# A change to a kernel

A Trainium2 kernel in Tile. Each change is traced through the code before it is run; then its result is given, and at the end why.

## The inputs

From the reference program:

~~~python
kernel_name = 'mk_hybrid_d1_jaxref_r8_64bb93'
~~~

The reference program's inputs, by name, type and shape:

~~~text
L0_attn_a_x: float32 [8, 512, 128]
L0_attn_a_Wq: float32 [128, 128]
L0_attn_a_Wk: float32 [128, 128]
L0_attn_a_Wv: float32 [128, 128]
L0_attn_a_Wb: float32 [16, 128]
L0_attn_a_Wo: float32 [128, 128]
L0_attn_a_conv_q: float32 [128, 4]
L0_attn_a_conv_k: float32 [128, 4]
L0_attn_a_conv_v: float32 [128, 4]
L0_attn_a_o_norm_w: float32 [8]
L0_attn_b_Wq: float32 [128, 128]
L0_attn_b_Wk: float32 [128, 128]
L0_attn_b_Wv: float32 [128, 128]
L0_attn_b_Wo: float32 [128, 128]
L0_attn_b_bo: float32 [128]
L0_ffn_Wg: float32 [128, 8]
L0_ffn_W1: float32 [8, 128, 256]
L0_ffn_W2: float32 [8, 256, 128]
~~~

## The kernel

This version passes the check below. Parts that the changes do not touch are left out, as marked.

~~~python
import math
import re
from contextlib import ExitStack
import concourse.bass as bass
import concourse.tile as tile
from concourse import mybir
from concourse.masks import make_identity
from concourse._compat import with_exitstack
F32 = mybir.dt.float32
BF16 = mybir.dt.bfloat16
I32 = mybir.dt.int32
AF = mybir.ActivationFunctionType
ALU = mybir.AluOpType
AX = mybir.AxisListType
PSUM = bass.MemoryType.PSUM
DRAM = bass.MemoryType.DRAM
P = 128
NH = 16
HD = 8
NB = 8
CH = 64
HB = 4
NE = 8
NF = 256
V1 = HD + 1
TK = 4
SUB = 4
# ... lines 28 to 30 left out
AHEAD_BY = 3
GENERAL = 5
SETS = 3
BUSY = 0.7
TURNED = {"f0": 1, "g0": 1, "f7": 1, "g7": 1}
QUERIES_ON_POOL = ()
ELU_ON_POOL = ()
CORRECTED_ON_POOL = tuple(range(8))
TAPS_ON_PE = 4
SUMS_ON_PE = ()
WHOLE_SUMS = True
# ... lines 42 to 48 stand in the diff
DIRECT = ()
STATS_ON_DVE = ()
PREPARED_ON_POOL = ()
HIDDEN = 3
KEPT_ON_DVE = ()
AHEAD_OF = 0
PLANS = 4
LANDS = 3.4
X_LANDS = 5.0
SWITCH = 0.3
MODE = 0.14
DEPENDENT = 0.07
PENALTY = True
WA_LANDS = 3.4
SLICES = (0, 4, 16)
ROOTS_SOON = (0, 1, 2)
PASSES = ((1, 0.0, {}), (1, 0.1, {}))
FAVOURED = {
    ("b", 0): 365, ("b", 3): 20, ("b", 4): 25, ("b", 5): -8, ("b", 6): -10, ("b", 7): -22, ("b", 7.5): 10,
    ("beside",): -5,
    ("ending",): 4,
    ("f", 0): -43, ("f", 1): 17, ("f", 2): -3, ("f", 3): -3, ("f", 4): -3, ("f", 5): 15, ("f", 6): 309, ("f",
# ... lines 71 to 88 left out
def after(engine):
# ... lines 90 to 93 left out
    at = None
# ... lines 95 to 97 left out
        self.state, self.key, self.part, self.steps = state, key, part, steps
        self.on = None
        self.done = self.spawned = 0
class Weaver:
# ... lines 102 to 106 left out
        self.now, self.on, self.lag = 0.0, None, 0.0
# ... lines 108 to 111 left out
    def took(self, engine, us, lag=0.1, table=None, lands=0.0):
        free = self.clock.get(engine, 0.0)
        if engine == "PE":
            if table != self.mode:
                self.mode = table
                free += MODE
        elif table and served(table, self.table) != self.table:
            self.table = served(table, self.table)
            free += 1.3
        start = max(free, self.now + after(engine) if engine == self.on else self.seen())
        start = snapped(start)
        self.clock[engine] = start + us
        step = self.stream.key, self.stream.done
        self.steps.append((engine, us, table, self.waited(engine), step, start))
        self.stream.done += 1
        self.now, self.on, self.lag = start + us + lands, engine, lag
        self.since, self.causes = self.now, [(len(self.steps) - 1, lands, lag, engine)]
    def waited(self, engine=None):
# ... lines 130 to 135 left out
    def overlaps(self, us):
        self.clock["PE"] -= us
        self.now -= us
# ... lines 139 to 151 left out
        for i, us, lag, on in self.causes + [(i, us, 0.0, None) for i, us in causes]:
# ... lines 153 to 156 left out
    def state(self):
        return self.now, self.on, self.lag, self.since, self.causes
    def spawn(self, steps, part=None):
        ended = Event()
        def run():
            yield from steps
            ended.at, ended.causes = self.seen(), self.waited()
        of = self.stream
        self.live.append(Stream(self.state(), (*of.key, of.spawned), part or of.part, run()))
        of.spawned += 1
        return ended
    def run(self):
# ... lines 169 to 180 left out
        while self.live:
# ... lines 182 to 186 left out
            if one.on == "PE" and self.waiting:
                self.waiting(starts[one] - self.clock.get("PE", 0.0))
# ... lines 189 to 205 left out
    def before_end(self):
# ... lines 207 to 214 left out
        while able:
            one = max(able, key=lambda i: (snapped(min(due[i], free[self.steps[i][0]])), self.steps[i][5], i))
            able.remove(one)
            engine, us, _, causes, step, _ = self.steps[one]
# ... lines 219 to 226 left out
class Slots:
    def __init__(self, weaver, pool, shape, key, n, held=None):
        self.weaver, self.pool, self.shape, self.key, self.held = weaver, pool, shape, key, held
# ... lines 230 to 233 left out
    def take(self, name):
        while not self.free:
            yield self.freed
        at, i = min(self.free)
        self.free.remove((at, i))
        self.weaver.joins(at, self.causes[i])
        if self.held:
            t = self.held[i]
        else:
            t = self.pool.tile(self.shape, F32, tag=f"{self.key}{i}", name=f"{self.key}_{name}")
        self.taken[id(t)] = t, i
        return t
    def need(self, n):
        while len(self.free) < n:
            yield self.freed
    def give(self, t):
        _, i = self.taken.pop(id(t))
        self.free.append((self.weaver.seen(), i))
        self.causes[i] = self.freed.causes = self.weaver.waited()
        self.freed.at = self.weaver.seen()
        self.freed = Event()
class Shape:
# ... lines 256 to 264 left out
    def rearrange(self, pattern, **sizes):
        old, new = (
            [part.strip("()").split() for part in re.findall(r"\(.*?\)|\w+", side)]
            for side in pattern.split("->")
        )
        for parts, n in zip(old, self.shape):
            known = math.prod(sizes[p] for p in parts if p in sizes)
            sizes.update({p: n // known for p in parts if p not in sizes})
        return Shape(math.prod(sizes[p] for p in parts) for parts in new)
    def unsqueeze(self, at):
        return Shape(self.shape[:at] + (1,) + self.shape[at:])
    def to_broadcast(self, shape):
        return Shape(shape)
class Quiet:
    def tile(self, shape, *args, **kw):
        return Shape(shape)
# ... lines 281 to 292 left out
        self.weaver, self.engine, self.key = weaver, engine, key
# ... lines 294 to 300 left out
def free_size(ap):
    n = 1
    for d in ap.shape[1:]:
        n *= d
    return n
def duration(key, op, args, kw):
    if op == "dma_start":
        return key, 0.4, 0.0, None, LANDS
    if key == "PE":
        mode = args[0].shape[0], args[2 if op == "matmul" else 1].shape[0]
        mode = None if mode == (P, P) else mode
        if op == "transpose":
            return key, 0.115, 0.2
        return key, max(free_size(args[2]) * 1.68e-3, 0.225), 0.2, mode
    out = args[0] if args else kw["out"]
    n = free_size(out)
    if op == "tensor_reduce":
        n = free_size(args[1])
# ... lines 319 to 330 stand in the diff
        return key, 0.2, 0.0
    return key, 0.12 + n * 1.04e-3, 0.0
@with_exitstack
# ... lines 334 to 336 left out
        weaver = Weaver(chains, {})
# ... lines 338 to 344 left out
        for _ in range(n):
# ... lines 346 to 366 left out
):
    nc = tc.nc
    B, T, D = x.shape
    NCH = T // CH
    ND = NH * HD
    const = ctx.enter_context(tc.tile_pool(name="const", bufs=1))
    dram = ctx.enter_context(tc.tile_pool(name="dram", bufs=2, space=DRAM))
    xp = ctx.enter_context(tc.tile_pool(name="xp", bufs=LEAD + 2))
    work = ctx.enter_context(tc.tile_pool(name="work", bufs=1))
    small = ctx.enter_context(tc.tile_pool(name="small", bufs=1))
    pair = ctx.enter_context(tc.tile_pool(name="pair", bufs=2))
    slots = ctx.enter_context(tc.tile_pool(name="slots", bufs=1))
    ps = ctx.enter_context(tc.tile_pool(name="ps", bufs=1, space=PSUM))
    factors = ps.tile([P, 2, 2, SUB, TK, HD], F32, name="factors")
    spawn = weaver.spawn
    pe = Timed(weaver, nc.tensor, "PE")
# ... lines 383 to 399 left out
    weaver.table = "sqrt"
# ... lines 401 to 408 left out
    ident = const.tile([P, P], F32, name="ident")
# ... lines 410 to 413 left out
    tri = const.tile([P, P], F32, name="tri")
# ... lines 415 to 425 left out
    nc.gpsimd.affine_select(
        out=hmask, in_=hmask, compare_op=ALU.is_ge, fill=0.0, base=HD - 1,
        pattern=[[HD, NH], [0, V1]], channel_multiplier=-1,
    )
    heads = const.tile([P, 32], F32, name="heads")
    nc.gpsimd.memset(heads, 0.0)
    nc.gpsimd.tensor_copy(heads[:, 0:NH], hmask[:, :, HD])
    wbeta = const.tile([P, 32], F32, name="wbeta")
    nc.gpsimd.memset(wbeta, 0.0)
    nc.gpsimd.tensor_copy(wbeta[:, 0:NH], wa[:, 3 * D :])
    rank = const.tile([P, HB, NE], F32, name="rank")
    for e in range(NE):
        nc.vector.memset(rank[:, :, e : e + 1], float(NE - e))
    mhalf = const.tile([P, HB], F32, name="mhalf")
    nc.gpsimd.memset(mhalf, -0.5)
# ... lines 441 to 447 stand in the diff
    nc.gpsimd.memset(late, 0.0)
    halo = const.tile([P, 3, NB, 3], F32, name="halo")
    nc.gpsimd.memset(halo, 0.0)
    sbd = const.tile([P, NB, NH, V1], F32, name="sbd")
# ... lines 452 to 457 stand in the diff
    long_banks = held_in(7 - GENERAL, [P, 512], "y", ps)
    ys = held_in(4, [P, NB, CH], "y")
    narrows = held_in(2, [P, P], "narrow")
    cvs = held_in(2, [P, NB, CH + 3], "cv")
    sts = held_in(3, [P, SUB + 1, HD, HD], "st")
    terms_ = held_in(2, [P, SUB, HD, HD, TK + 1], "terms")
    kts = held_in(2, [P, SUB, HD, TK], "kt")
    pjs = held_in(2, [P, SUB, TK, HD, V1], "pj")
    pos = held_in(1, [P, TK, SUB, HD, HD], "po")
    mns = held_in(1, [P, 4 * D], "mn")
# ... lines 468 to 474 stand in the diff
    hTs = held_in(HIDDEN, [P, HB * P], "hT")
    xns = held_in(LANES + 1, [P, HB, D], "xn")
    ms = [held_in(2, [P, HB, D], f"m{i}") for i in range(SETS)]
    wts = held_in(ROWS, [P, 2 * NF], "wt")
    sets = Slots(weaver, None, None, "set", SETS, list(range(SETS)))
    def loading_later_weights():
        for w, by in ((wb, b_wT), (wob, b_woT), (bob, b_bo.to_broadcast([P, D]))):
# ... lines 482 to 484 left out
        for e in range(NE):
            for to, by in [(slice(0, NF), f_w1[e])] + [
                (slice(NF + f * D, NF + (f + 1) * D), f_w2[e, f * P : (f + 1) * P, :]) for f in range(2)
# ... lines 488 to 493 left out
    def weights_of_taps():
        for s in (1, 2, 0):
            if s == 1:
                weaver.goes_on(WA_LANDS)
            pt = yield from banks.take(f"wa_{s}")
# ... lines 499 to 506 left out
            pt = yield from banks.take(f"wc_{s}")
# ... lines 508 to 515 left out
    def centred(w, n, name):
        pt = yield from banks.take(f"cw_{name}")
# ... lines 518 to 526 left out
    def fire(*key):
        fired(*key).at, fired(*key).causes = weaver.seen(), weaver.waited()
# ... lines 529 to 531 left out
    def layer_norm(xt, name, tag):
        mean = small.tile([P, HB], F32, tag="mean" + tag, name=f"mean_{name}")
        for j in range(HB):
            yield "ACT"
            act.activation(
                squares, xt[:, j, :], AF.Identity, scale=-(float(D) ** -1.5),
                accum_out=mean[:, j : j + 1],
            )
        ss = small.tile([P, HB], F32, tag="ss" + tag, name=f"ss_{name}")
        for j in range(HB):
            yield "ACT"
            act.activation(
                squares, xt[:, j, :], AF.Square, bias=mean[:, j : j + 1], scale=float(D) ** -0.5,
                accum_out=ss[:, j : j + 1],
            )
        rs = small.tile([P, 2, HB], F32, tag="rs" + tag, name=f"rs_{name}")
# ... lines 548 to 554 stand in the diff
        for j in range(HB):
            yield "ACT"
            act.activation(
                xn[:, j, :], xt[:, j, :], AF.Identity, bias=rs[:, 1, j : j + 1],
                scale=rs[:, 0, j : j + 1],
            )
        return xn
    def first_layer_norm(xt):
        seen = small.tile([P, HB, 6], F32, tag="seen", name="seen")
        mv = small.tile([P, HB, 2], F32, tag="mv", name="mv")
        yield "DVE"
        for j in range(HB):
            yield "DVE"
            dve.bn_stats(seen[:, j], xt[:, j, :])
# ... lines 569 to 579 left out
        for j in range(HB):
            yield "DVE"
            dve.tensor_scalar(
                xn[:, j, :], xt[:, j, :], mv[:, j, 0:1], rs[:, j : j + 1], ALU.subtract, ALU.mult
            )
        return xn
    def inverse_deviation(xt, mean, name, tag, rs=None):
        nb = xt.shape[1]
        ss = small.tile([P, HB], F32, tag="ss" + tag, name=f"ss_{name}")[:, 0:nb]
        for j in range(nb):
            yield "ACT"
            act.activation(
                squares, xt[:, j, :], AF.Square, bias=mean[:, j : j + 1], scale=float(D) ** -0.5,
                accum_out=ss[:, j : j + 1],
            )
        if rs is None:
            rs = small.tile([P, HB], F32, tag="rs" + tag, name=f"rs_{name}")[:, 0:nb]
# ... lines 597 to 603 stand in the diff
            pe.matmul(
                out[32 * g : 32 * (g + 1), 0:P], w, src[:, g * P : (g + 1) * P], start=True, stop=True
            )
            if g:
                weaver.overlaps(0.185)
    def halves(out, w, src):
        for g in range(4):
            pe.matmul(
                out[32 * g : 32 * (g + 1), 0:P], w, src[:, g : NB : 4], start=True, stop=True
            )
            if g:
                weaver.overlaps(0.185)
    def transposed(src, dst, name, n=None):
        n = n or src.shape[1]
        pt = yield from banks.take(f"pt_{name}")
# ... lines 619 to 626 left out
    NS = CH // TK
    ready = {}
    def prepare(c):
# ... lines 630 to 633 left out
        xt = xp.tile([P, HB, D], F32, tag="x", name=f"x_{n}")
# ... lines 635 to 641 left out
        xnT = work.tile([P, NB, CH + 3], F32, tag="xnTa", name=f"xnT_{n}")
        pt = yield from banks.take(f"pt_{n}")
# ... lines 644 to 654 left out
        y_of, of = {}, {}
        def taken():
# ... lines 657 to 660 left out
            of["qk"] = pair.tile([P, 2, HD, CH], F32, tag="qk", name=f"qk_{c}", bufs=1)
            of["vv"] = pair.tile([P, HD, CH], F32, tag="vv", name=f"vv_{c}", bufs=1)
            of["be"] = pair.tile([P, CH], F32, tag="be", name=f"be_{c}", bufs=1)
            of["kq"] = pair.tile([P, 2, CH, HD], F32, tag="kq", name=f"kq_{c}", bufs=AHEAD_BY)
# ... lines 665 to 667 left out
            of["nrm"] = pair.tile([P, 2, CH], F32, tag="nrm", name=f"nrm_{c}", bufs=AHEAD_BY)
            of["qks"] = pair.tile([P, TK, NS], F32, tag="qk0", name=f"qk0_{c}", bufs=AHEAD_BY)
# ... lines 670 to 685 left out
        def norms_of(s, y):
# ... lines 687 to 693 left out
            yield "POOL" if CLAMP_ON_POOL else "DVE"
# ... lines 695 to 698 left out
        def near_norms(s, k):
            nrm = of["nrm"]
            flat = of["sq"][s].rearrange("p t d -> p (t d)")
            yield "ACT"
            act.activation(flat, k.rearrange("p d t -> p (d t)"), AF.Square)
            yield "DVE"
            dve.tensor_reduce(nrm[:, s], flat.rearrange("p (d t) -> p t d", d=HD), AX.X, ALU.add)
            weaver.took("DVE", 0.4)
# ... lines 707 to 712 stand in the diff
                yield fired("squared", c, s)
            yield fired("over heads", c, 0)
            pq = pair.tile([P, CH, HD], F32, tag="t80", name=f"pq_{c}", bufs=1)
            flat = pq.rearrange("p t d -> p (t d)")
            by_step = flat.rearrange("p (b i s) -> p b i s", b=NB, i=TK)
            yq, yk = (y_of[s].rearrange("p b (s i) -> p b s i", i=TK) for s in range(2))
            for to, i, j in ((0, 0, 0), (1, 1, 1), (2, 1, 0), (3, 2, 3)):
                yield "POOL"
                pool.tensor_tensor(by_step[:, :, to], yq[:, :, :, i], yk[:, :, :, j], ALU.mult)
                weaver.took("POOL", 0.2)
# ... lines 723 to 827 left out
        def back():
# ... lines 829 to 851 left out
            W = pair.tile([P, CH, 2 * HD], F32, tag="W", name=f"W_{c}", bufs=AHEAD_BY)
# ... lines 853 to 891 left out
        def substituted(W, kn, spare, kk):
            ns = W.shape[1] // TK
# ... lines 894 to 900 left out
            dve.tensor_tensor(pr, W2[:, :, 1, 0:HD], k2[:, :, 0, :], ALU.mult)
            yield "DVE"
            dve.tensor_reduce(kk[:, 0:n2], pr, AX.X, ALU.add)
            yield "DVE"
            dve.tensor_tensor(
                w01, W2[:, :, 0, :], kk[:, 0:n2].unsqueeze(2).to_broadcast([P, n2, 2 * HD]), ALU.mult
            )
            yield "DVE"
            dve.tensor_tensor(W2[:, :, 1, :], W2[:, :, 1, :], w01, ALU.add)
            pr = spare.rearrange("p (s i j) d -> p s i j d", i=2, j=2)
            for i in range(2):
                yield "DVE"
                dve.tensor_tensor(
# ... lines 914 to 919 stand in the diff
            taken = spare.rearrange("p (s i w) d -> p s i (w d)", i=2, w=2)
            for j in range(2):
                yield "DVE"
                dve.tensor_tensor(
                    taken, W4[:, :, j, :].unsqueeze(2).to_broadcast([P, ns, 2, 2 * HD]),
                    kk2[:, :, :, j].unsqueeze(3).to_broadcast([P, ns, 2, 2 * HD]), ALU.mult,
                )
                yield "DVE"
                dve.tensor_tensor(W4[:, :, 2:4, :], W4[:, :, 2:4, :], taken, ALU.add)
        spawn(back())
        yield from all_of([fired("projected", c, i) for i in range(4)])
    def preparing():
        if TAPS_ON_PE:
            spawn(weights_of_taps())
        for c in range(NCH):
# ... lines 935 to 938 left out
            if c == 0:
                spawn(loading_later_weights())
                def centring():
                    yield from centred(wg[:, 0:NE], NE, "wg")
                    yield fired("wb")
                    yield from centred(wb, 3 * D, "wb")
                    for e in range(NE):
                        yield fired("expert", e)
                        yield from centred(resident[e][:, 0:NF], NF, f"w1_{e}")
                        fire("resident", e)
                spawn(centring())
# ... lines 950 to 956 stand in the diff
                yield fired("all ready", 0)
            yield "ACT"
            act.copy(Wk, Wp[:, g * SUB : (g + 1) * SUB, :, 0:HD])
# ... lines 960 to 965 stand in the diff
                kt.rearrange("p s d i -> p s i d"), knp[:, g * SUB : (g + 1) * SUB]
            )
            weaver.took("POOL" if on else "ACT", 0.13)
        return pj, Wk, kt, spawn(values(), ("values",))
    def beside(slot, S):
        yield "ACT"
# ... lines 972 to 977 stand in the diff
            yield ("recur", c)
            yield fired("ready", c)
            if c >= 3:
                yield fired("added", c - 3)
            Wp, knp, qnp, nrm, qk = ready.pop(c)
# ... lines 983 to 988 stand in the diff
                s0 = g * SUB
                st = after
                last = c + 1 == NCH and g + 1 == NS // SUB
                if not last:
                    after = yield from sts.take(f"{c}_{g + 1}")
# ... lines 994 to 1007 stand in the diff
                        S.unsqueeze(1).to_broadcast([P, TK, HD, HD]),
                        Wk[:, s].unsqueeze(2).to_broadcast([P, TK, HD, HD]),
                        ALU.mult,
# ... lines 1011 to 1016 stand in the diff
                        vg[:, s].rearrange("p i m -> p m i").unsqueeze(2)
                        .to_broadcast([P, HD, HD, TK]),
                        kt[:, s].unsqueeze(1).to_broadcast([P, HD, HD, TK]),
                        ALU.mult,
# ... lines 1021 to 1034 stand in the diff
                        weaver.pauses(2.0)
                        if c > 0:
                            yield fired("vn", c - 1)
                        if not vns:
                            vns.append(pair.tile([P, NS, TK, HD], F32, tag="vn", name=f"vn_{c}", bufs=1))
# ... lines 1040 to 1045 stand in the diff
                    po = yield from pos.take(f"{c}_{g}")
                    terms_of = po.rearrange("p j s m d -> p (j s m d)").rearrange(
                        "p (d j s m) -> p d j s m", d=HD, j=TK, s=SUB
                    )
                    def output(i):
                        for j in range(2):
                            yield "POOL"
                            q = qnp[:, s0 : s0 + SUB, 2 * i + j, :]
                            if c in SUMS_ON_PE:
                                pool.tensor_tensor(
                                    terms_of[:, :, 2 * i + j],
                                    st[:, i : i + SUB].rearrange("p s m d -> p d s m"),
                                    q.rearrange("p s d -> p d s").unsqueeze(3)
# ... lines 1059 to 1065 stand in the diff
                                q.unsqueeze(2).to_broadcast([P, SUB, HD, HD]), ALU.mult,
                            )
                        if not (WHOLE_SUMS or c in SUMS_ON_PE):
                            yield "DVE"
                            dve.tensor_reduce(
                                op[:, s0 : s0 + SUB, 2 * i : 2 * i + 2, :].rearrange("p s j m -> p j s m"),
                                po[:, 2 * i : 2 * i + 2], AX.X, ALU.add,
                            )
                    multiplied = [spawn(output(i)) for i in range(2)]
                    yield from all_of(multiplied)
                    sts.give(st)
                    to = op[:, s0 : s0 + SUB].rearrange("p s j m -> p j s m")
                    if c in SUMS_ON_PE:
                        ps_o = yield from banks.take(f"po_{c}_{g}")
                        sums = ps_o[:, 0 : SUB * TK * HD]
                        yield "PE"
                        for d in range(HD):
                            pe.matmul(sums, ident, terms_of[:, d].rearrange("p j s m -> p (j s m)"), start=(d == 0), stop=(d == HD - 1))
                        yield "ACT"
                        act.copy(to, sums.rearrange("p (j s m) -> p j s m", j=TK, s=SUB))
                        banks.give(ps_o)
                    elif WHOLE_SUMS:
                        yield "DVE"
                        dve.tensor_reduce(to, po, AX.X, ALU.add)
# ... lines 1090 to 1095 stand in the diff
    def ending(c, vns, o, op, nrm, qk, summed):
        yield fired("prepared", c)
        by = [qk[:, i].unsqueeze(2).to_broadcast([P, NS, HD]) for i in range(TK)]
        yield from all_of(summed)
        if c > 0:
            yield fired("delta", c - 1)
        vn = vns[0]
        oc = pair.tile([P, NS, TK, HD], F32, tag="so", name=f"oc_{c}", bufs=1)
        dve, on = (pool, "POOL") if c in CORRECTED_ON_POOL else (dve_, "DVE")
        yield on
        dve.tensor_tensor(
            oc[:, :, 0:2, :], vn[:, :, 0:2, :],
            qk[:, 0:2].rearrange("p i s -> p s i").unsqueeze(3).to_broadcast([P, NS, 2, HD]),
# ... lines 1109 to 1130 left out
        act.activation(rms, rms, AF.Sqrt, scale=1.0 / HD)
        yield "DVE"
        dve.reciprocal(rms, rms)
        on = pair.tile([P, HD, CH], F32, tag="so", name=f"on_{c}", bufs=1)
        yield "DVE"
        dve.tensor_tensor(
            on.rearrange("p m t -> p t m"), o, rms.unsqueeze(2).to_broadcast([P, CH, HD]), ALU.mult
        )
        weaver.took("DVE", 0.35)
# ... lines 1140 to 1142 left out
        sco = dram.tile([NB, NH * HD, CH], F32, tag="sco", name=f"sco_{c}")
        yield "SP"
        sp.dma_start(sco.rearrange("b (h m) t -> (b h) m t", m=HD), on)
        oT = work.tile([P, NB, CH], F32, tag="oT", name=f"oT_{c}", bufs=2)
        yield "SP"
# ... lines 1148 to 1161 stand in the diff
            banks.give(pt)
            yield "SP"
            for b in range(nb):
                sp.dma_start(
                    scw[:, b * P : (b + 1) * P], cT[b * NE : (b + 1) * NE]
# ... lines 1167 to 1169 left out
        def expert(e):
            if e < TURNED.get(name[:2], 0):
                taken = yield from m_.take(f"xs_{name}_{e}")
                xs = taken[:, 0:nb]
                yield "POOL"
# ... lines 1175 to 1191 left out
        py = yield from long_banks.take(f"py_{name}")
        summed = None
        for i in range(2 * NE):
# ... lines 1195 to 1218 left out
            summed = spawn(second())
# ... lines 1220 to 1225 left out
        pt = yield from banks.take(f"pty_{name}")
# ... lines 1227 to 1233 left out
    def moe(xt, name, tag):
        nb = xt.shape[1]
        xnT_ = yield from xns.take(f"xnT_{name}")
        xnT = xnT_.rearrange("p b d -> p (b d)")
        yield from transposed(xt, xnT, name)
        own = yield from sets.take(name)
        tag = f"s{own}"
        m_ = ms[own]
# ... lines 1242 to 1265 left out
        def row(key):
            return small.tile([P, HB], F32, tag=key + tag, name=f"{key}_{name}")[:, 0:nb]
# ... lines 1268 to 1295 left out
        def first_of_largest(p, k):
# ... lines 1297 to 1304 left out
            dve.tensor_tensor(marked, marked, rank[:, 0:nb], ALU.mult)
            r = row(f"r{k}")
            yield "DVE"
            dve.tensor_reduce(r, marked, AX.X, ALU.max)
# ... lines 1309 to 1311 left out
        m1 = yield from first_of_largest(lg, 0)
        lg2 = small.tile([P, HB, NE], F32, tag="lg2" + tag, name=f"lg2_{name}")[:, 0:nb]
        yield "DVE"
# ... lines 1315 to 1321 stand in the diff
        dve.tensor_tensor(
            weighed, hots, wk.unsqueeze(3).to_broadcast([P, 2, nb, NE]), ALU.mult
        )
# ... lines 1325 to 1331 stand in the diff
        po = yield from banks.take(f"po_{name}")
        yield "PE"
        whole = name in ADDED_ON_PE
        rows = xt.rearrange("p b d -> p (b d)")
        if whole:
            pe.matmul(po[:, 0 : nb * D], ident, rows, start=True, stop=False)
# ... lines 1338 to 1349 left out
    def attend(c, lo, r, xnT, rk, rq, att):
# ... lines 1351 to 1355 left out
        v1 = yield from vs.take(n)
        mn = yield from mns.take(n)
        queries, keys = (
# ... lines 1359 to 1362 left out
        def project():
# ... lines 1364 to 1382 left out
            for sign in (1, 0):
                for scale, part in zip(scales, parts):
                    yield "ACT"
                    act.activation(
                        mn[:, part] if sign else pp[:, part], pp[:, part], AF.Relu,
                        scale=scale[:, sign : sign + 1],
# ... lines 1389 to 1400 left out
        def elus():
            yield fired("exponentials", n)
            yield "DVE"
            dve.tensor_tensor(ph, pp_of[0], mn, ALU.add)
            banks.give(pp_of[0])
        pp_of = []
        projecting = spawn(project())
        adding = spawn(elus())
        if c == 0:
            yield from all_of([fired("projected", TAPS_ON_PE - 1, s) for s in range(3)])
        kv = yield from kvs.take(n)
        def outer(w):
            yield adding
            yield projecting
            yield "POOL"
# ... lines 1416 to 1455 stand in the diff
                if i == 0:
# ... lines 1457 to 1466 stand in the diff
            for i in range(2):
                pe.transpose(pt[:, i * P : (i + 1) * P], queries[:, i], ident)
# ... lines 1469 to 1475 stand in the diff
        yield from all_of(summed)
        kvs.give(kv)
        dn = yield from dns.take(n)
        if c > 0:
            yield turned
            pS_ = yield from banks.take(f"pS_{n}")
            pS = pS_[:, 0 : 2 * NH * V1].rearrange("p (i h e) -> p i h e", i=2, h=NH)
            yield "PE"
            if c not in ADDED_ON_DVE:
                pe.matmul(
                    pS.rearrange("p i h e -> p (i h e)"), ident, nd.rearrange("p i h e -> p (i h e)"),
# ... lines 1487 to 1499 left out
        sums = nd if c == 0 else pS
# ... lines 1501 to 1516 left out
        def keep():
            if c + 1 < NCH:
                sb = sbd[:, 2 * j : 2 * j + 4].rearrange("p (w i) h e -> p i w (h e)", w=2)
                yield from banks.need(2)
                pus, sums = [], []
# ... lines 1522 to 1526 left out
                on_pe = c > 0 and c not in KEPT_ON_DVE
# ... lines 1528 to 1557 left out
    def linear_attention(c, lo, xt, tag):
        nb = xt.shape[1]
# ... lines 1560 to 1562 left out
        xnT_ = yield from xns.take(f"xnT_{n}")
        xnT = xnT_.rearrange("p b d -> p (b d)")
# ... lines 1565 to 1580 left out
        rk, rq = (
            small.tile([P, 2, HB], F32, tag=key + tag, name=f"{key}_{n}")[:, :, 0:nb]
            for key in ("rk", "rq")
        )
        if on_dve:
            seen = small.tile([P, HB, 6], F32, tag="seen" + tag, name=f"seen_{n}")
            mv = small.tile([P, HB, 2], F32, tag="mv" + tag, name=f"mv_{n}")
            for k in range(nb):
                yield "DVE"
                dve.bn_stats(seen[:, k], xt[:, k])
            for k in range(nb):
                yield "DVE"
                dve.bn_aggr(mv[:, k], seen[:, k])
# ... lines 1594 to 1600 stand in the diff
        pool.tensor_scalar(rk[:, 1], rk[:, 0], -1.0, None, ALU.mult)
        for i in range(2):
            for w in range(2):
# ... lines 1604 to 1606 left out
        yield "POOL"
        pool.tensor_tensor(xt, xt, bob.unsqueeze(1).to_broadcast([P, nb, D]), ALU.add)
        att = yield from xns.take(f"att_{n}")
        fire("att", c, lo)
        yield from all_of([spawn(attend(c, lo, r, xnT, rk, rq, att)) for r in range(nb // 2)])
        pt = yield from banks.take(f"pt_t_{n}")
        yield "PE"
        by_half = pt.rearrange("p (r w i t) -> p r i w t", w=2, i=2, t=CH)
        for at in range(nb):
# ... lines 1616 to 1636 left out
    def of_rows(c, lo, nb, tag):
        n = f"{c}" if nb == HB else f"{c}_{lo}"
        part = c + lo / HB
        xt = xts[c][:, lo : lo + nb]
# ... lines 1641 to 1651 left out
    def keep_busy(gap):
        if gap < 0.6 or not banks.free or weaver.clock.get("PE", 0.0) < WA_LANDS:
            return
        at, i = min(banks.free)
        gap -= max(0.0, at - weaver.clock.get("PE", 0.0))
        n = int(BUSY * gap / 0.22)
        if n > 0:
            banks.free.remove((at, i))
            pt = ps.tile([P, 4, P], F32, tag=f"s{i}", name="busy")
# ... lines 1661 to 1669 left out
    weaver.waiting = keep_busy
# ... lines 1671 to 1677 left out
def kernel(**inputs):
# ... lines 1679 to 1700 left out
    for name, v in laid.items():
        v = _np.ascontiguousarray(v)
        arrays[f"in_{name}_dram"] = v
        args.append(nc.dram_tensor(f"in_{name}_dram", v.shape, _mybir.dt.from_np(v.dtype), kind="ExternalInput").ap())
    for i, (shape, dtype) in enumerate(_OUTS):
        dt = _mybir.dt.from_np(_np.dtype(dtype))
        args.append(nc.dram_tensor(f"out_{i}_dram", shape, dt, kind="ExternalOutput").ap())
# ... lines 1708 to 1711 left out
~~~

## The check

Each version is built for the chip and then run in the instruction-level simulator with its race detector on. The run must end, and the outputs must be finite and agree with the reference within bounds. A version can fail by a data race, a semaphore race, a deadlock, NaN or inf, wrong values, a read of memory that it has not written, or a refusal by the build. The simulator fills memory that was never written with NaN and refuses most reads of bytes that still belong to an earlier tile. Tile gives a tile its slot at its first write; tiles of one tag take their slots in the order in which the code first writes them, while other ready work may be reordered; a deadlock over slots is found when the kernel is built.

## Change 1, to the kernel above

~~~diff
--- before.py
+++ after.py
@@ -42,7 +42,7 @@
 CLAMP_ON_POOL = True
 ADDED_ON_PE = ()
 ADDED_ON_DVE = ()
-QUERIES_ON_POOL = ()
+STATES_ON_PE = ()
 KEYS_ON_POOL = ()
 BURST = NE - 3
 NEAR_NORMS = ()
@@ -319,12 +319,14 @@
     if key == "ACT":
         table = TABLE_OF.get(args[2]) if op == "activation" else None
         scale = args[2] if op == "mul" else kw.get("scale", 1.0)
-        more = (0.19 if "bias" in kw else 0.0) + (0.0 if isinstance(scale, float) else 0.08)
+        more = (0.1 if "bias" in kw else 0.0) + (0.0 if isinstance(scale, float) else 0.06)
         return key, 0.2 + more + n * 0.76e-3, 0.1, table
     if key == "POOL" and ALU.pow in args:
-        return key, 1.05, 0.1
+        return key, 0.4 + n * 0.16, 0.1
     if key == "POOL":
-        return key, 0.2 + n * (1.72e-3 if n > 512 else 2.1e-3), 0.1
+        if op == "tensor_copy":
+            return key, 0.16 + n * 1.3e-3, 0.1
+        return key, 0.18 + n * (1.73e-3 if n > 512 else 2.15e-3), 0.1
     if op == "reciprocal":
         return key, 0.11 + n * 6.5e-3, 0.0
     if op == "bn_stats":
@@ -441,7 +443,7 @@
     signs = const.tile([P, 2, HB], F32, name="signs")
     for k in range(2):
         nc.gpsimd.memset(signs[:, k], k - 0.5)
-    kv_ = const.tile([P, 2, NH, V1, HD], F32, name="kv")
+    kv_ = const.tile([P, 2, NH, HD, HD], F32, name="kv")
     taps = kv_.rearrange("p w h e d -> p (w h e d)")[:, 0 : 12 * D].rearrange("p (s k d) -> p s k d", s=3, k=4)
     wc = [taps[:, s] for s in range(3)]
     late = const.tile([P, NB, 3], F32, name="late")
@@ -452,6 +454,9 @@
     v1s = [const.tile([P, 2, NH, V1], F32, name=f"v1_{i}") for i in range(2)]
     for i in range(2):
         nc.gpsimd.memset(v1s[i], 1.0)
+    cbs = [const.tile([P, P], F32, name=f"cb_{i}") for i in range(SETS)]
+    for i in range(SETS):
+        nc.gpsimd.memset(cbs[i], 0.0)
     def held_in(n, shape, key, pool_=slots):
         return Slots(weaver, pool_, shape, key, n)
     banks = held_in(GENERAL, [P, 512], "s", ps)
@@ -468,7 +473,7 @@
     phs = held_in(2, [P, 4 * D], "ph")
     vs = Slots(weaver, None, None, "v", 2, v1s)
     kvs = Slots(weaver, None, None, "kv", 1, [kv_])
-    qss = held_in(1, [P, 2, 6 * V1 * HD], "qs")
+    qss = held_in(1, [P, 2, NH // 2 * HD * HD], "qs")
     qTs = held_in(1, [P, 2, P], "qT")
     nds = held_in(1, [P, 2, NH, V1], "nd")
     dns = held_in(1, [P, 2, NH], "dn")
@@ -548,7 +553,6 @@
         yield "POOL"
         pool.tensor_scalar(rs[:, 0], ss, LN_EPS, None, ALU.add)
         pool.tensor_tensor(rs[:, 0], rs[:, 0], mhalf, ALU.pow)
-        weaver.took("POOL", 0.8)
         pool.tensor_scalar(rs[:, 1], mean, float(D) ** 0.5, None, ALU.mult)
         pool.tensor_tensor(rs[:, 1], rs[:, 1], rs[:, 0], ALU.mult)
         xn = work.tile([P, HB, D], F32, tag="xn" + tag, name=f"xn_{name}")
@@ -597,7 +601,6 @@
         yield "POOL"
         pool.tensor_scalar(rs, ss, LN_EPS, None, ALU.add)
         pool.tensor_tensor(rs, rs, mhalf[:, 0:nb], ALU.pow)
-        weaver.took("POOL", 0.8)
         return rs
     def narrow(out, w, src, n):
         for g in range(n):
@@ -707,6 +710,7 @@
             fire("over heads", c, s)
             yield "DVE"
             dve.tensor_scalar(nrm[:, s], nrm[:, s], ATT_A_EPS * ATT_A_EPS, None, ALU.max)
+            weaver.took("DVE", 0.3)
             fire("norms", c, s)
         def q_by_k():
             for s in range(2):
@@ -914,6 +918,7 @@
                     pr[:, :, i], k4[:, :, 0:2, :],
                     W4[:, :, 2 + i, 0:HD].unsqueeze(2).to_broadcast([P, ns, 2, HD]), ALU.mult,
                 )
+                weaver.took("DVE", 0.4 * ns / NS)
             kk2 = kk.rearrange("p (s i j) -> p s i j", i=2, j=2)
             yield "DVE"
             dve.tensor_reduce(kk2, pr, AX.X, ALU.add)
@@ -950,7 +955,9 @@
     oTs = {}
     def projections(c, g, Wp, knp):
         pj = yield from pjs.take(f"{c}_{g}")
-        kt = yield from kts.take(f"{c}_{g}")
+        kt = None
+        if c not in STATES_ON_PE:
+            kt = yield from kts.take(f"{c}_{g}")
         Wk = factors[:, g % 2, 0]
         def values():
             if (g + 1) * SUB > SLICES[1] and c == 0:
@@ -960,6 +967,8 @@
             yield "ACT"
             act.copy(pj[:, :, :, :, HD], Wp[:, g * SUB : (g + 1) * SUB, :, HD:])
             weaver.took("ACT", 0.13)
+            if c in STATES_ON_PE:
+                return
             on = c in KEYS_ON_POOL
             yield "POOL" if on else "ACT"
             (pool.tensor_copy if on else act.copy)(
@@ -972,6 +981,7 @@
         act.copy(slot, S)
         weaver.took("ACT", 0.06)
     def recurring():
+        held = state = None
         after = yield from sts.take("0_0")
         nc.vector.memset(after[:, 0], 0.0)
         for c in range(NCH):
@@ -983,6 +993,9 @@
             vns = []
             o = pair.tile([P, CH, HD], F32, tag="o", name=f"o_{c}")
             op = o.rearrange("p (s i) m -> p s i m", i=TK)
+            on_pe = c in STATES_ON_PE
+            if on_pe and held is None:
+                held = yield from banks.take("states")
             summed = []
             next_pj, next_Wk, next_kt, next_values = yield from projections(c, 0, Wp, knp)
             for g in range(NS // SUB):
@@ -994,14 +1007,22 @@
                 pj = next_pj
                 yield next_values
                 Wk, kt = next_Wk, next_kt
-                vg = factors[:, g % 2, 1].rearrange("p s i m -> p s (i m)")
-                vg = vg.rearrange("p s (m i) -> p s i m", i=TK)
+                vg = factors[:, g % 2, 1]
+                if not on_pe:
+                    vg = vg.rearrange("p s i m -> p s (i m)").rearrange("p s (m i) -> p s i m", i=TK)
                 terms = yield from terms_.take(f"{c}_{g}")
                 if g + 1 < NS // SUB:
                     next_pj, next_Wk, next_kt, next_values = yield from projections(c, g + 1, Wp, knp)
                 for s in range(SUB):
                     S = st[:, s]
-                    placed = spawn(beside(terms[:, s, :, :, TK], S), ("beside",))
+                    if on_pe:
+                        if state is None:
+                            state = held[:, 0 : HD * HD].rearrange("p (m d) -> p m d", m=HD)
+                            placed = None
+                        else:
+                            S = state
+                    else:
+                        placed = spawn(beside(terms[:, s, :, :, TK], S), ("beside",))
                     yield "DVE"
                     dve.tensor_tensor(
                         pj[:, s, :, :, 0:HD],
@@ -1011,6 +1032,26 @@
                     )
                     yield "DVE"
                     dve.tensor_reduce(vg[:, s], pj[:, s], AX.X, ALU.add)
+                    to = st[:, s + 1] if s + 1 < SUB or last else after[:, 0]
+                    if on_pe:
+                        by_key = terms[:, s].rearrange("p m d i -> p (m d i)")[:, 0 : TK * HD * HD]
+                        yield "DVE"
+                        dve.tensor_tensor(
+                            by_key.rearrange("p (i m d) -> p i m d", i=TK, m=HD),
+                            vg[:, s].unsqueeze(3).to_broadcast([P, TK, HD, HD]),
+                            knp[:, s0 + s].unsqueeze(2).to_broadcast([P, TK, HD, HD]),
+                            ALU.mult,
+                        )
+                        if placed:
+                            yield placed
+                        yield "PE"
+                        for i in range(TK):
+                            pe.matmul(
+                                held[:, 0 : HD * HD], ident, by_key[:, i * HD * HD : (i + 1) * HD * HD],
+                                start=(placed is None and i == 0), stop=(i == TK - 1),
+                            )
+                        placed = spawn(beside(to, state), ("beside",))
+                        continue
                     yield "DVE"
                     dve.tensor_tensor(
                         terms[:, s, :, :, 0:TK],
@@ -1021,14 +1062,14 @@
                     )
                     yield placed
                     yield "DVE"
-                    to = st[:, s + 1] if s + 1 < SUB or last else after[:, 0]
-                    yield "DVE"
                     dve.tensor_reduce(to, terms[:, s], AX.X, ALU.add)
                 terms_.give(terms)
-                kts.give(kt)
+                if not on_pe:
+                    kts.give(kt)
                 pjs.give(pj)
+                placed_last = placed if on_pe else None
                 def outputs(
-                    st=st, c=c, g=g, s0=s0, op=op, qnp=qnp, vns=vns, vg=vg,
+                    reached=placed_last, st=st, c=c, g=g, s0=s0, op=op, qnp=qnp, vns=vns, vg=vg,
                     copied=None if last else after
                 ):
                     def keep():
@@ -1040,6 +1081,8 @@
                         yield "ACT"
                         act.copy(vns[0][:, s0 : s0 + SUB], vg)
                     kept = spawn(keep())
+                    if reached:
+                        yield reached
                     if copied is not None:
                         yield "POOL"
                         pool.tensor_copy(st[:, SUB], copied[:, 0])
@@ -1059,7 +1102,7 @@
                                     .to_broadcast([P, HD, SUB, HD]),
                                     ALU.mult,
                                 )
-                                weaver.took("POOL", 0.3)
+                                weaver.took("POOL", 0.08)
                                 continue
                             pool.tensor_tensor(
                                 po[:, 2 * i + j], st[:, i : i + SUB],
@@ -1090,6 +1133,9 @@
                     pos.give(po)
                     yield kept
                 summed.append(spawn(outputs(), ("outputs",)))
+            if on_pe and c + 1 not in STATES_ON_PE:
+                yield placed
+                banks.give(held)
             fire("recurred", c)
             fire("tail", c)
             spawn(ending(c, vns, o, op, nrm, qk, summed), ("ending",))
@@ -1148,14 +1194,14 @@
         sp.dma_start(oT, sco.rearrange("b c t -> c b t"))
         oTs[c] = oT.rearrange("p (j i) t -> p j (i t)", i=2)
         fire("delta", c)
-    def all_experts(xt, xnT, cb, name, m_):
+    def all_experts(xt, xnT, cb, cb_, name, m_):
         nb = xt.shape[1]
         scaled = {}
         scw = dram.tile([NE, HB * P], F32, tag="scw", name=f"scw_{name}")
         def spread():
             pt = yield from banks.take(f"pw_{name}")
             yield "PE"
-            pe.transpose(pt[0 : nb * NE, 0:P], cb.rearrange("p b e -> p (b e)"), ident)
+            pe.transpose(pt[:, 0:P], cb_, ident)
             cT = small.tile([HB * NE, P], F32, tag="cT", name=f"cT_{name}", bufs=2)[0 : nb * NE]
             yield "ACT"
             act.copy(cT, pt[0 : nb * NE, 0:P])
@@ -1315,7 +1361,8 @@
         dve.scalar_tensor_tensor(lg2, hots[:, 0], -3.0e38, lg, ALU.mult, ALU.add)
         yield from first_of_largest(lg2, 1)
         yield scales["weights"]
-        cb = small.tile([P, HB, NE], F32, tag="base" + tag, name=f"cb_{name}")[:, 0:nb]
+        cb_ = cbs[own]
+        cb = cb_[:, 0 : nb * NE].rearrange("p (b e) -> p b e", b=nb)
         yield "DVE"
         weighed = near(2, nb, NE)
         yield "DVE"
@@ -1325,7 +1372,7 @@
         yield "DVE"
         dve.tensor_reduce(cb, weighed.rearrange("p k b e -> p b e k"), AX.X, ALU.add)
         long_banks.give(pl)
-        yield from all_experts(xt, xnT_, cb, name, m_)
+        yield from all_experts(xt, xnT_, cb, cb_, name, m_)
         sets.give(own)
     def add_projected(xt, lhsT, w, name):
         nb = xt.shape[1]
@@ -1416,40 +1463,43 @@
             pool.tensor_tensor(
                 kv[:, w],
                 keys[:, w].rearrange("p (h d) -> p h d", d=HD).unsqueeze(2)
-                .to_broadcast([P, NH, V1, HD]),
-                v1[:, w].unsqueeze(3).to_broadcast([P, NH, V1, HD]),
+                .to_broadcast([P, NH, HD, HD]),
+                v1[:, w, :, 0:HD].unsqueeze(3).to_broadcast([P, NH, HD, HD]),
                 ALU.mult,
             )
         yield from all_of([spawn(outer(w)) for w in range(2)])
         mns.give(mn)
         kvf = kv.rearrange("p w h e d -> p w (h e d)")
         nd = yield from nds.take(n)
-        def by_q(lo, hi):
-            nh = hi - lo
-            m = nh * V1 * HD
-            yield from banks.need(2)
+        def prefixes(to, i, w, src):
+            of = slice(i * CH, (i + 1) * CH)
+            pe.matmul(to[w * CH : (w + 1) * CH], tri[of, of], src[of, w], start=True, stop=True)
+            if i or w:
+                weaver.overlaps(max(1.68e-3 * free_size(to), 0.225) - 0.01)
+        def by_q(half):
+            nh = NH // 2
+            lo, m = half * nh, nh * HD * HD
+            yield from banks.need(3)
             pcs = []
             for i in range(2):
-                pc = yield from banks.take(f"pc_{n}_{lo}_{i}")
+                pc = yield from banks.take(f"pc_{n}_{half}_{i}")
                 pcs.append(pc)
+            pk = yield from banks.take(f"pk_{n}_{half}")
             yield "PE"
             for i in range(2):
-                of = slice(i * CH, (i + 1) * CH)
                 for w in range(2):
-                    pe.matmul(
-                        pcs[i][w * CH : (w + 1) * CH, 0:m], tri[of, of],
-                        kvf[of, w, lo * V1 * HD : hi * V1 * HD], start=True, stop=True,
-                    )
-                    if i or w:
-                        weaver.overlaps(1.68e-3 * m - 0.01)
-            qs = yield from qss.take(f"{n}_{lo}")
+                    prefixes(pcs[i], i, w, kvf[:, :, half * m : (half + 1) * m])
+            for w in range(2):
+                prefixes(pk[:, 0:D], half, w, keys)
+            summing = spawn(denominators(half, pk))
+            qs = yield from qss.take(f"{n}_{half}")
             for i in range(2):
                 yield "DVE"
                 dve.tensor_tensor(
-                    qs[:, i, 0:m].rearrange("p (h e d) -> p h e d", h=nh, e=V1),
-                    pcs[i][:, 0:m].rearrange("p (h e d) -> p h e d", h=nh, e=V1),
-                    queries[:, i, lo * HD : hi * HD].rearrange("p (h d) -> p h d", d=HD).unsqueeze(2)
-                    .to_broadcast([P, nh, V1, HD]),
+                    qs[:, i].rearrange("p (h e d) -> p h e d", h=nh, e=HD),
+                    pcs[i].rearrange("p (h e d) -> p h e d", h=nh, e=HD),
+                    queries[:, i, lo * HD : (lo + nh) * HD].rearrange("p (h d) -> p h d", d=HD).unsqueeze(2)
+                    .to_broadcast([P, nh, HD, HD]),
                     ALU.mult,
                 )
                 banks.give(pcs[i])
@@ -1457,10 +1507,17 @@
                     weaver.moves(-DEPENDENT)
             yield "DVE"
             dve.tensor_reduce(
-                nd[:, :, lo:hi].rearrange("p i h e -> p i (h e)"),
-                qs[:, :, 0:m].rearrange("p i (m d) -> p i m d", d=HD), AX.X, ALU.add,
+                nd[:, :, lo : lo + nh, 0:HD], qs.rearrange("p i (h e d) -> p i h e d", h=nh, e=HD), AX.X, ALU.add
             )
             qss.give(qs)
+            yield summing
+        def denominators(i, pk):
+            sums = pk[:, 0:D]
+            yield "DVE"
+            dve.tensor_tensor(sums, sums, queries[:, i], ALU.mult)
+            yield "DVE"
+            dve.tensor_reduce(nd[:, i, :, HD], sums.rearrange("p (h d) -> p h d", d=HD), AX.X, ALU.add)
+            banks.give(pk)
         def turn():
             pt = yield from banks.take(f"pt_q_{n}")
             yield "PE"
@@ -1469,7 +1526,7 @@
             yield "ACT"
             act.copy(qT, pt[:, 0 : 2 * P].rearrange("p (i t) -> p i t", i=2))
             banks.give(pt)
-        summed = [spawn(by_q(lo, hi)) for lo, hi in ((0, 6), (6, 11), (11, 16))]
+        summed = [spawn(by_q(half)) for half in range(2)]
         if c > 0:
             qT = yield from qTs.take(n)
             turned = spawn(turn())
@@ -1594,7 +1651,6 @@
             yield "POOL"
             pool.tensor_scalar(rk[:, 0], mv[:, 0:nb, 1], LN_EPS, None, ALU.add)
             pool.tensor_tensor(rk[:, 0], rk[:, 0], mhalf[:, 0:nb], ALU.pow)
-            weaver.took("POOL", 0.8)
         else:
             yield from inverse_deviation(xt, mean, n, tag, rk[:, 0])
         yield "POOL"
~~~

### Trace

1. Inventory, in diff order.
- Constants: the second `QUERIES_ON_POOL = ()` goes and `STATES_ON_PE = ()` arrives.
- `duration`: new cost numbers for ACT and POOL.
- `kv_`: [P,2,16,9,8] becomes [P,2,16,8,8]; `taps` stays a view of it.
- `cbs`: three [P,P] const tiles, memset to 0.
- `qss`: [P,2,432] becomes [P,2,512].
- `weaver.took` calls are removed (layer norm, deviation, linear attention) or added (norms, `substituted`).
- `projections`, `recurring`, `outputs`: branches on `c in STATES_ON_PE`, `to` moved up, one `yield "DVE"` dropped.
- `all_experts` and `moe`: `cb` becomes a view of `cbs[own]`, and a full 128x128 transpose is issued.
- `attend`: `kv` loses its ones column, `by_q` runs over two halves of 8 heads, and `prefixes`, `denominators` and bank `pk` are new. `banks.need(2)` becomes 3.

2. Is `QUERIES_ON_POOL` still defined? The top block, right after `TURNED`, holds `QUERIES_ON_POOL = ()`, outside the diff. The removed line was a duplicate, so the name survives.

3. Cost model. `n` is set by `n = free_size(out)` before the ACT and POOL branches, so `0.4 + n * 0.16` has its operand. These numbers steer the order of issue; the hardware semaphores come from Tile's own tracking. In `substituted`, `ns` is local and `NS` is set in `prepare`'s enclosing scope before use.

4. `kv_` size. The tile has 2*16*8*8 = 2048 elements per partition. `taps` takes 12*128 = 1536, which fits. The rearrange gives 3*4*128 = 1536.

5. Space. `kv_` saves 1024 B, `qs` adds 2*80*4 = 640 B, `cbs` adds 1536 B, and the `base` tiles disappear at 128 B a tag. Growth is under 1.2 KiB. The total cannot be formed from the printed lines, so no refusal can be derived.

6. Recurrence with `STATES_ON_PE = ()`. For every `c`, `on_pe` is False, `held` and `state` stay None, and the bank take is skipped. `kt` is taken in `projections` and given by `if not on_pe: kts.give(kt)`, so takes and gives balance. `vg` gets the same two rearranges as before. `placed` is spawned at each `s`, and `yield placed` still precedes the reduce over `terms[:, s]`, so column TK is written before it is read. `to` at s=0 is `st[:, 1]`. At s=3 it is `after[:, 0]`, with `after` already taken at the top of `g`; at the last group it is `st[:, 4]`. `last` is set earlier in the same trip. `reached` is None, so `outputs` behaves as before. The dropped yield carried no instruction. All PE code for the states is dead here.

7. Experts' weights. Could the transpose read unwritten bytes? `cb_` is [P,128]. The reduce writes columns 0:nb*NE, which is 0:32 for nb=4; the rest comes from `nc.gpsimd.memset(cbs[i], 0.0)`. With a smaller nb after a larger one, columns up to 32 may hold finite old weights. They reach only rows of `pt` at or above nb*NE, and `act.copy(cT, pt[0 : nb * NE, 0:P])` skips those. Transpose shapes are 128x128 in, 128x128 out, fp32 into one bank. Element order: `"p (b e) -> p b e"` puts b*8+e where the old flattening put it. `own` lies in 0..2, and `sets.give(own)` comes after `all_experts`. The reduce's output shape [P,nb,NE] is unchanged.

8. `kv` contents. Out is `kv[:, w]` of [P,16,8,8]; keys broadcast over e, and `v1[:, w, :, 0:HD].unsqueeze(3)` broadcasts over d. Both are SBUF on Pool. Flattened, `kvf` is [P,2,1024].

9. Prefix matmuls. For half 0, m = 8*64 = 512 and the slice is 0:512; for half 1 it is 512:1024. At i=0, w=0, `tri[0:64,0:64]` is stationary, `kvf[0:64, 0, 0:512]` moves, and the output is `pcs[0][0:64]`, 512 fp32 = 2048 B, exactly one bank. At i=1, w=1, rows 64:128 go to `pcs[1][64:128]`. Do two row tiles meet in one bank? `pcs[0]` receives only rows 0:64, `pcs[1]` only rows 64:128, and `pk` only row group `half`. The Trainium skill's PSUM page warns that different row tiles writing one bank and quadrant collide; three distinct banks keep them apart. Within a bank, w=0 and w=1 use quadrants 0-1 and 2-3, so the second `start=True` clears none of the first's bits.

10. Is the denominator the same number? Formerly column e=8 of kv was key*1, prefixed, multiplied by the query and summed over d. Now `prefixes(pk[:, 0:D], half, w, keys)` prefixes `keys[of, w]`, [64,128], into partitions w*64 onward: exactly the rows that `nd[:, i]` uses for i=half. `denominators` multiplies by `queries[:, i]` and writes `nd[:, i, :, HD]`, [P,16]. Half 0 covers i=0 and half 1 covers i=1, all heads each. Numerators cover both i and heads lo:lo+8 with e 0:8. Together all of [2,16,9] in `nd` is written before `all_of(summed)` ends, because `by_q` closes with `yield summing`.

11. Operand rules. `tensor_tensor(sums, sums, queries[:, i])` has one PSUM input and one SBUF input, an fp32 PSUM output, and an identical in-place pattern. The Trainium skill's PSUM page bars two PSUM inputs; only one is present. PSUM columns 0:128 on all 128 partitions come from both w matmuls. The numerator reduce has free dims 2,8,8,8 in, no more than the `po` reduce [P,TK,SUB,HD,HD], and 2,8,8 out. The shapes agree. Starts are partition 0.

12. Lifetimes. `keys` and `queries` are read inside `by_q`, and `pk` is given after its last read is issued. `mn` is given after `outer`, and the keys used are the same views `outer` read; `elus` writes `ph`. Where `ph` is given is left out, but queries already had to live until `summed`.

13. Banks: can `need(3)` lock? GENERAL is 5. Half 0 takes three with no yield between `need` and the takes, leaving 2; half 1 waits holding none. `pcs[0]`, `pcs[1]` and `pk` are each given after DVE work only. Half 1 may hold three while waiting for the single `qs`, but half 0 then needs only DVE to reach `qss.give(qs)`. `turn` needs one bank and returns it. `kvs` and `nds` have one slot each, so another attend cannot hold three in the middle. Other printed holders wait on their own engine work. Left-out holders stay unseen.

14. Scoping. `denominators` is defined after `by_q`, but `by_q` runs only once `summed` is built, after both. Its `sums` is local, so the outer `sums = nd if c == 0 else pS` is untouched.

15. Weighing. No fault was reached. The riskiest new access is the in-place product in `pk` feeding `nd[:, i, :, HD]`, closed by `yield summing` and by the separate bank. What remains is hidden bank holders against `need(3)` and the unseen SBUF total. The forecast is a pass.

Verdict before the run: it passes the check (chance of passing: 88 in 100).

### Result

The version passed the check.

## Why change 1 passed

A near version failed with a data race:

~~~text
PsumBankConflict: PSUM bank conflict (core 0): PE WRITE(s_pk_b0_0_2536) and the earlier PE WRITE(s_pk_b0_0_2536) both use PSUM bank 3, partitions 0-31, and nothing orders them: the earlier instruction is PE instruction #807 and engine PE is only synchronized with PE instructions through #794. PSUM collision: two Tensor Engine matmuls from different row tiles (stationary operands at SBUF partitions 0 and 64, tiling mode 64x64) write the same PSUM bank quadrant (partitions 0-63 and 0-63) without ordering. The PE array runs different row tiles of one tiling mode concurrently; on trn2 this is NRT error 1004 (PSUM_COLLISION) at 4 or more fp32 columns per matmul and silently wrong sums at 1-2 colu [cut]
~~~

From that version to this one (the hunks that bear on the fault; 2 others are left out):

~~~diff
--- before.py
+++ after.py
@@ -1480,21 +1480,17 @@
             nh = NH // 2
             lo, m = half * nh, nh * HD * HD
-            yield from banks.need(3 - half)
+            yield from banks.need(3)
             pcs = []
             for i in range(2):
                 pc = yield from banks.take(f"pc_{n}_{half}_{i}")
                 pcs.append(pc)
-            if not half:
-                pk = yield from banks.take(f"pk_{n}")
-                sums_of_keys.append(pk)
+            pk = yield from banks.take(f"pk_{n}_{half}")
             yield "PE"
             for i in range(2):
                 for w in range(2):
                     prefixes(pcs[i], i, w, kvf[:, :, half * m : (half + 1) * m])
-            if not half:
-                for i in range(2):
-                    for w in range(2):
-                        prefixes(pk[:, i * D : (i + 1) * D], i, w, keys)
-                summing = spawn(denominators())
+            for w in range(2):
+                prefixes(pk[:, 0:D], half, w, keys)
+            summing = spawn(denominators(half, pk))
             qs = yield from qss.take(f"{n}_{half}")
             for i in range(2):
@@ -1515,16 +1511,12 @@
             )
             qss.give(qs)
-            if not half:
-                yield summing
-        def denominators():
-            pk = sums_of_keys[0][:, 0 : 2 * D].rearrange("p (i h) -> p i h", i=2)
-            yield "DVE"
-            dve.tensor_tensor(pk, pk, queries, ALU.mult)
-            yield "DVE"
-            dve.tensor_reduce(
-                nd[:, :, :, HD], pk.rearrange("p i (h d) -> p i h d", d=HD), AX.X, ALU.add
-            )
-            banks.give(sums_of_keys[0])
-        sums_of_keys = []
+            yield summing
+        def denominators(i, pk):
+            sums = pk[:, 0:D]
+            yield "DVE"
+            dve.tensor_tensor(sums, sums, queries[:, i], ALU.mult)
+            yield "DVE"
+            dve.tensor_reduce(nd[:, i, :, HD], sums.rearrange("p (h d) -> p h d", d=HD), AX.X, ALU.add)
+            banks.give(pk)
         def turn():
             pt = yield from banks.take(f"pt_q_{n}")
~~~

The easiest place to break is `pk`, the new bank for the key prefixes. `prefixes` takes its stationary operand from `tri[of, of]`, so `i` chooses SBUF rows 0:64 or 64:128, while `w` chooses the output partitions. In this version `pk = yield from banks.take(f"pk_{n}_{half}")` gives each half its own bank, and `prefixes(pk[:, 0:D], half, w, keys)` fixes the row tile. Within that bank only `w` changes, giving partitions 0:64 and 64:128, which are different quadrants.

The near version took one `pk` and ran `prefixes(pk[:, i * D : (i + 1) * D], i, w, keys)` over both `i`. Its message names `s_pk_b0_0_2536`, stationary partitions 0 and 64, and output partitions 0-63 for both writes. That fits `i=0, w=0` against `i=1, w=0`. Columns 0:128 and 128:256 do not overlap, but they share a bank and its quadrants.

The deciding rule is in the message and in the Trainium skill's PSUM page: TensorE writes from different row tiles of one tiling mode must not reach one bank quadrant without ordering. PE queue order does not supply that ordering. `pcs[i]` was already separate per `i` in both versions. Two hunks between the versions are left out, but the message points at the `pk` writes.

On a chip. No chip run of this version is shown, and a pass in the simulator leaves that open.

The trace in hindsight. The forecast was right. Step 9 decided it: it assigned `pcs[0]`, `pcs[1]` and `pk` one row group each and asked whether two row tiles meet in one bank, which is the near version's fault. Step 10 shows that splitting the denominators by `i` still fills all of `nd`. Steps 12 and 13 rest partly on left-out lines: the definition of `queries, keys`, where `ph` is given, and the other bank holders. The pass settles the doubt over `need(3)` and the unseen SBUF total for this build. Step 15 ranked the in-place product in `pk` as the riskiest access, while the near run shows the matmul writes to that bank as the sharper risk; both were closed in the trace.

To carry over. When a change packs matmuls whose stationary operands start at different SBUF partitions into PSUM, list for each bank the row tile and output quadrants of every write. Disjoint columns and issue order on the PE do not separate two row tiles of one tiling mode in one bank quadrant.
